# A change to a kernel

A Trainium2 kernel in Tile for eight cores. Each change is traced through the code before it is run; then its result is given, and at the end why.

## The inputs

From the reference program:

~~~python
kernel_name = 'mk_seq_postln_d1_jaxref_r8_0e9e3f'
~~~

The reference program's inputs, by name, type and shape, before any split over the cores:

~~~text
L0_attn_x: bfloat16 [4, 1024, 256]
L0_attn_Wq: bfloat16 [256, 2048]
L0_attn_Wk: bfloat16 [256, 512]
L0_attn_Wv: bfloat16 [256, 512]
L0_attn_Wo: bfloat16 [2048, 256]
L0_ffn_gate_w: bfloat16 [8, 256]
L0_ffn_w_up: bfloat16 [704, 256]
L0_ffn_w_gate: bfloat16 [704, 256]
L0_ffn_w_down: bfloat16 [256, 704]
L0_ffn_up_A: bfloat16 [8, 16, 256]
L0_ffn_up_B: bfloat16 [8, 704, 16]
L0_ffn_gate_A: bfloat16 [8, 16, 256]
L0_ffn_gate_B: bfloat16 [8, 704, 16]
L0_ffn_down_A: bfloat16 [8, 16, 704]
L0_ffn_down_B: bfloat16 [8, 256, 16]
~~~

## The kernel

This version passes the check below.

~~~python
from contextlib import ExitStack
import ml_dtypes
import numpy as np
import concourse.bass as bass
import concourse.tile as tile
from concourse import mybir
BF = mybir.dt.bfloat16
F32 = mybir.dt.float32
U32 = mybir.dt.uint32
H16 = mybir.dt.float16
ACT = mybir.ActivationFunctionType
ALU = mybir.AluOpType
AX = mybir.AxisListType
EN = mybir.EngineType
SCALE = 1.0 / float(np.sqrt(128.0))
NEG = -1e30
EPS = 1e-5
def input_shard_spec():
    return {"L0_attn_x": (("core_a", "core_b"), None, None)}
def _masks():
    r = np.arange(128)[:, None] % 64
    j = np.arange(64)[None, :]
    cur = np.where(j <= r, 0.0, NEG)
    prev = np.where(j > r, 0.0, NEG)
    none = np.full((128, 64), NEG)
    even = np.concatenate([cur, prev], 1)
    odd = np.concatenate([prev, cur], 1)
    first = np.concatenate([cur, none], 1)
    norm = np.concatenate([even, even, odd, odd], 1)
    firsts = np.concatenate([np.concatenate([first, first, odd, odd], 1), norm], 0)
    return norm.astype(ml_dtypes.bfloat16), firsts.astype(ml_dtypes.bfloat16)
def kernel(tc, ins, outs):
    nc = tc.nc
    x = ins["L0_attn_x"][0]
    Wq, Wk, Wv, Wo = (ins["L0_attn_" + n] for n in ("Wq", "Wk", "Wv", "Wo"))
    g = lambda n: ins["L0_ffn_" + n]
    out = outs[0][:, :, :].flatten_outer_dims()
    pid = nc.partition_id()
    par = pid % 2
    norm, firsts = _masks()
    c_mask = nc.inline_tensor(norm, name="c_mask")
    c_first = nc.inline_tensor(firsts, name="c_first")
    c_ident = nc.inline_tensor(np.eye(128).astype(ml_dtypes.bfloat16), name="c_ident")
    c_ident2 = nc.inline_tensor(np.tile(np.eye(64), (2, 2)).astype(ml_dtypes.bfloat16), name="c_ident2")
    c_identh = nc.inline_tensor(np.eye(128).astype(np.float16), name="c_identh")
    c_identf = nc.inline_tensor(np.eye(128).astype(np.float32), name="c_identf")
    c_iota = nc.inline_tensor(np.tile((np.arange(128) // 16)[None, :], (128, 1)).astype(np.float16), name="c_iota")
    osel = np.zeros((8, 2, 8), np.float32)
    for p in range(8):
        osel[p, :, p ^ 1] = 1.0
    c_osel = nc.inline_tensor(osel.reshape(16, 8), name="c_osel")
    groups = [list(range(8))]
    with ExitStack() as es:
        P1 = es.enter_context(tc.tile_pool(name="p1", bufs=1))
        W = es.enter_context(tc.tile_pool(name="work", bufs=2))
        W3 = es.enter_context(tc.tile_pool(name="work3", bufs=3))
        PB = es.enter_context(tc.tile_pool(name="psb", bufs=2, space=bass.MemoryType.PSUM))
        PS = es.enter_context(tc.tile_pool(name="pss", bufs=4, space=bass.MemoryType.PSUM))
        def big():
            return PB.tile([128, 1024], F32, name="big", tag="big")
        def small(dt=F32):
            return PS.tile([128, 512 if dt == F32 else 1024], dt, name="small" + str(dt)[-4:], tag="small")
        es.enter_context(tc.manual_schedule(engines={EN.PE, EN.Activation, EN.DVE, EN.Pool}))
        xs = P1.tile([128, 5, 256], BF, name="xs")
        ident = P1.tile([128, 128], BF, name="ident")
        ident2 = P1.tile([128, 128], BF, name="ident2")
        wk = P1.tile([128, 2, 512], BF, name="wk")
        wq = P1.tile([128, 2, 2048], BF, name="wq")
        wv = P1.tile([128, 2, 512], BF, name="wv")
        maskf = P1.tile([128, 512], BF, name="maskf")
        mask = P1.tile([128, 512], BF, name="mask")
        identh = P1.tile([128, 128], H16, name="identh")
        warm = P1.tile([128, 512], BF, name="warm")
        nc.vector.memset(warm[:], 0.0)
        tiny = P1.tile([128, 1], F32, name="tiny")
        nc.vector.memset(tiny[:], 0.0)
        Wr = lambda w: w.rearrange("(c p) n -> p c n", p=128)
        nc.sync.dma_start(out=xs[:, 0, :], in_=x[384:512, :])
        nc.scalar.dma_start(out=ident[:], in_=c_ident[:, :])
        nc.sync.dma_start(out=xs[:, 1:5, :], in_=x[bass.ds(par * 512, 512), :].rearrange("(t p) d -> p t d", p=128))
        nc.scalar.dma_start(out=wk[:], in_=Wr(Wk[:, :]))
        nc.scalar.dma_start(out=wq[:, :, 0:512], in_=Wr(Wq[:, 0:512]))
        nc.scalar.activation(out=tiny[:], in_=tiny[:], func=ACT.Exp)
        nc.sync.dma_start(out=maskf[:], in_=c_first[bass.ds(par * 128, 128), :])
        nc.sync.dma_start(out=ident2[:], in_=c_ident2[:, :])
        nc.sync.dma_start(out=wq[:, :, 512:1024], in_=Wr(Wq[:, 512:1024]))
        nc.sync.dma_start(out=wv[:], in_=Wr(Wv[:, :]))
        nc.sync.dma_start(out=mask[:], in_=c_mask[:, :])
        nc.sync.dma_start(out=wq[:, :, 1024:1536], in_=Wr(Wq[:, 1024:1536]))
        nc.sync.dma_start(out=identh[:], in_=c_identh[:, :])
        nc.sync.dma_start(out=wq[:, :, 1536:2048], in_=Wr(Wq[:, 1536:2048]))
        ubs = P1.tile([64, 8, 11, 16], BF, name="ubs")
        gbs = P1.tile([64, 8, 11, 16], BF, name="gbs")
        for t, n in ((ubs, "up_B"), (gbs, "gate_B")):
            nc.sync.dma_start(out=t[:].rearrange("p e l r -> p e (l r)"),
                              in_=g(n).rearrange("e (p l) r -> p e (l r)", l=11))
        dbs = P1.tile([64, 8, 4, 16], BF, name="dbs")
        nc.sync.dma_start(out=dbs[:].rearrange("p e l r -> p e (l r)"),
                          in_=g("down_B").rearrange("e (p l) r -> p e (l r)", l=4))
        wo = P1.tile([128, 16, 256], BF, name="wo")
        nc.sync.dma_start(out=wo[:], in_=Wo[:, :].rearrange("(h p) n -> p h n", p=128))
        gws = P1.tile([8, 256], BF, name="gws")
        nc.sync.dma_start(out=gws[:], in_=g("gate_w")[:, :])
        wds = P1.tile([128, 3, 64], BF, name="wds")
        nc.sync.dma_start(out=wds[:, 0:2, :], in_=g("w_down")[:, 640:704].rearrange("(c p) h -> p c h", p=128))
        nc.sync.dma_start(out=wds[:, 2, :], in_=g("down_A").rearrange("e r h -> (e r) h")[:, 640:704])
        identf = P1.tile([128, 128], F32, name="identf")
        nc.sync.dma_start(out=identf[:], in_=c_identf[:, :])
        iota = P1.tile([128, 128], H16, name="iota")
        nc.sync.dma_start(out=iota[:], in_=c_iota[:, :])
        oselt = P1.tile([2, 8], F32, name="oselt")
        nc.sync.dma_start(out=oselt[:], in_=c_osel[bass.ds(pid * 2, 2), :])
        mhalf = P1.tile([128, 4], F32, name="mhalf")
        nc.gpsimd.memset(mhalf[:], -0.5)
        eb9 = P1.tile([2, 1], F32, name="eb9")
        nc.gpsimd.memset(eb9[:], float(np.e))
        def evac(e, o, i):
            if e == "a":
                nc.scalar.copy(out=o, in_=i)
            else:
                nc.vector.tensor_copy(out=o, in_=i)
        mm = nc.tensor.matmul
        wps = big()
        for _ in range(8):
            mm(wps[:, 0:512], warm[:, 0:128], warm[:], start=True, stop=True, skip_group_check=True)
        xT = P1.tile([128, 2, 640], BF, name="xT")
        for c in range(2):
            ps = small(BF)
            for t in range(5):
                nc.tensor.transpose(ps[:, t * 128:(t + 1) * 128], xs[:, t, c * 128:(c + 1) * 128], ident[:])
            evac("av"[c], xT[:, c, :], ps[:, 0:640])
        kT = P1.tile([128, 4, 832], H16, name="kT")
        vA = P1.tile([128, 4, 512], H16, name="vA")
        vB = P1.tile([128, 4, 512], H16, name="vB")
        qT = P1.tile([128, 4, 8, 4, 64], H16, name="qT")
        def kproj(h):
            def f(e):
                ps = small()
                for c in range(2):
                    mm(ps[:], wk[:, c, h * 128:(h + 1) * 128], xT[:, c, 128:640], start=c == 0, stop=c == 1)
                pv = ps[:].rearrange("p (m a j) -> p m a j", m=4, a=2)
                evac("a", kT[:, h, 0:256].rearrange("p (m j) -> p m j", m=4), pv[:, :, 0, :])
                evac("v", kT[:, h, 320:576].rearrange("p (m j) -> p m j", m=4), pv[:, :, 1, :])
            return f
        def khalo(e):
            ps = small()
            for h in range(4):
                for c in range(2):
                    mm(ps[:, h * 64:(h + 1) * 64], wk[:, c, h * 128:(h + 1) * 128], xT[:, c, 64:128],
                       start=c == 0, stop=c == 1)
            evac(e, kT[:, :, 256:320], ps[:, 0:256].rearrange("p (h j) -> p h j", h=4))
        def kpair(h, n):
            if n % 2 == 0:
                o, st = (n // 2) * 64, 256
            else:
                o, st = ((n - 1) // 2) * 64, 320
            return kT[:, h, o:o + 2 * st].rearrange("p (a b) -> p a b", a=2)[:, :, 0:64]
        def vproj(m):
            def f(e):
                ps = small()
                for c in range(2):
                    mm(ps[:], xT[:, c, (m + 1) * 128:(m + 2) * 128], wv[:, c, :], start=c == 0, stop=c == 1)
                if m >= 0:
                    evac(e, vA[:, m, :], ps[:])
                    nc.gpsimd.tensor_copy(out=vB[0:64, m, :], in_=vA[0:64, m, :])
                    if m < 3:
                        nc.gpsimd.tensor_copy(out=vB[64:128, m + 1, :], in_=vA[64:128, m, :])
                else:
                    evac(e, vB[64:128, 0, :], ps[64:128, :])
            return f
        def qproj(h, r):
            def f(e):
                hq = h * 4 + r
                ps = small()
                for c in range(2):
                    mm(ps[:], wq[:, c, hq * 128:(hq + 1) * 128], xT[:, c, 128:640], start=c == 0, stop=c == 1)
                o, i = qT[:, h, :, r, :], ps[:].rearrange("p (n j) -> p n j", n=8)
                if e == "a":
                    nc.scalar.mul(out=o, in_=i, mul=SCALE)
                else:
                    nc.vector.tensor_scalar(out=o, in0=i, scalar1=SCALE, scalar2=None, op0=ALU.mult)
            return f
        wuT = P1.tile([128, 2, 704], BF, name="wuT")
        wgT = P1.tile([128, 2, 704], BF, name="wgT")
        wdT = P1.tile([128, 6, 256], BF, name="wdT")
        daT = P1.tile([128, 6, 128], BF, name="daT")
        ubT = P1.tile([128, 704], BF, name="ubT")
        gbT = P1.tile([128, 704], BF, name="gbT")
        dbT = P1.tile([128, 256], BF, name="dbT")
        aaT = P1.tile([128, 2, 2, 128], BF, name="aaT")
        gwT = P1.tile([128, 2, 8], BF, name="gwT")
        nc.sync.dma_start_transpose(out=wuT[:], in_=g("w_up")[:, :])
        nc.sync.dma_start_transpose(out=wgT[:], in_=g("w_gate")[:, :])
        for i, n in enumerate(("up_A", "gate_A")):
            nc.sync.dma_start_transpose(out=aaT[:, i, :, :], in_=g(n).rearrange("e r h -> (e r) h"))
        nc.sync.dma_start_transpose(out=wdT[:, 0:5, :], in_=g("w_down")[:, 0:640])
        nc.sync.dma_start_transpose(out=daT[:, 0:5, :], in_=g("down_A").rearrange("e r h -> (e r) h")[:, 0:640])
        def prep_d(e):
            ps = small(BF)
            for o in (0, 64):
                for c in range(3):
                    nc.tensor.transpose(ps[o:o + 64, c * 128:(c + 1) * 128], wds[:, c, :], ident[:])
            evac(e, wdT[:, 5, :], ps[:, 0:256])
            evac(e, daT[:, 5, :], ps[:, 256:384])
        srs = {}
        def prep_b0(s, d, L):
            sr = P1.tile([64, L, 8, 16], BF, name="sr" + d.name)
            nc.gpsimd.tensor_copy(out=sr[:].rearrange("p l e r -> p e l r"), in_=s[:])
            srs[d.name] = sr
        def prep_b(d, L):
            def f(e):
                sr = srs[d.name]
                ps = small(BF)
                for l in range(L):
                    nc.tensor.transpose(ps[:, l * 64:(l + 1) * 64], sr[:, l, :, :].rearrange("p e r -> p (e r)"), ident[0:64, 0:64])
                evac(e, d[:].rearrange("p (q l) -> p q l", l=L), ps[:, 0:L * 64].rearrange("p (l q) -> p q l", l=L))
            return f
        def prep_g(e):
            ps = small(BF)
            for c in range(2):
                nc.tensor.transpose(ps[:, c * 8:(c + 1) * 8], gws[:, c * 128:(c + 1) * 128], ident[0:8, 0:8])
            evac(e, gwT[:], ps[:, 0:16].rearrange("p (c e) -> p c e", c=2))
        aT = P1.tile([128, 16, 512], H16, name="aT")
        units = [(hf, h) for hf in range(2) for h in range(4)]
        St, Nm, Ex, Sm, Pn_, PT_, O_ = ({} for _ in range(7))
        def att_s(u):
            hf, h = units[u]
            S = St[u] = big()
            for b in range(2):
                mk = maskf if (hf == 0 and b == 0) else mask
                hb = slice(b * 64, (b + 1) * 64)
                mm(S[:, b * 512:(b + 1) * 512], ident2[hb, :], mk[hb, :], start=True, stop=True, skip_group_check=True)
            for t in range(8):
                n, rp = hf * 4 + t // 2, t % 2
                mm(S[:, t * 128:(t + 1) * 128].rearrange("p (a b) -> p a b", a=2),
                   qT[:, h, n, rp * 2:rp * 2 + 2, :].rearrange("p a b -> p (a b)"),
                   kpair(h, n), start=False, stop=True, skip_group_check=True)
        def att_r(u):
            nm = Nm[u] = W3.tile([128, 8], F32, name="nm")
            nc.vector.tensor_reduce(out=nm[:], in_=St[u][:].rearrange("p (t k) -> p t k", t=8), axis=AX.X, op=ALU.max, negate=True)
        def att_x(u, a, b):
            if a == 0:
                Ex[u] = W3.tile([128, 8, 128], H16, name="Pt")
                Sm[u] = W3.tile([128, 8], F32, name="sm")
            for t in range(a, b):
                nc.scalar.activation(out=Ex[u][:, t, :], in_=St[u][:, t * 128:(t + 1) * 128], func=ACT.Exp,
                                     bias=Nm[u][:, t:t + 1], scale=1.0, accum_out=Sm[u][:, t:t + 1])
        def att_n(u, split=8):
            rc = W3.tile([128, 8], F32, name="rc")
            Pn = Pn_[u] = W3.tile([128, 8, 128], H16, name="Pn")
            nc.vector.reciprocal(out=rc[:], in_=Sm[u][:])
            for eng, ts in ((nc.vector, slice(split, 8)), (nc.gpsimd, slice(0, split))):
                if ts.start == ts.stop:
                    continue
                w = ts.stop - ts.start
                eng.tensor_tensor(out=Pn[:, ts, :], in0=Ex[u][:, ts, :],
                                  in1=rc[:, ts].unsqueeze(2).to_broadcast([128, w, 128]), op=ALU.mult)
        def att_t(u):
            pp = small(H16)
            for t in range(8):
                nc.tensor.transpose(pp[:, t * 128:(t + 1) * 128], Pn_[u][:, t, :], identh[:])
            PT = PT_[u] = W3.tile([128, 4, 256], H16, name="PT")
            nc.vector.tensor_copy(out=PT[:].rearrange("p a b -> p (a b)"), in_=pp[:])
        def att_v(u, es_="av"):
            hf, h = units[u]
            for b in range(2):
                O = small()
                for i in range(2):
                    n = hf * 4 + b * 2 + i
                    v = vA[:, (n - 1) // 2, :] if n % 2 else vB[:, n // 2, :]
                    mm(O[:, i * 256:(i + 1) * 256], v[:, h * 128:(h + 1) * 128], PT_[u][:, b * 2 + i, :], start=True, stop=True)
                n0 = hf * 4 + b * 2
                evac(es_[b], aT[:, h * 4:(h + 1) * 4, n0 * 64:(n0 + 2) * 64].rearrange("p r (n j) -> p n r j", n=2),
                     O[:].rearrange("p (n r j) -> p n r j", n=2, r=4))
        yh = P1.tile([128, 4, 256], H16, name="yh")
        yT = P1.tile([128, 2, 512], H16, name="yT")
        mT = P1.tile([128, 2, 512], H16, name="mT")
        md = P1.tile([128, 512], H16, name="md")
        m8 = P1.tile([128, 4, 8], F32, name="m8")
        lmx = P1.tile([2, 2], F32, name="lmx")
        both = P1.tile([2, 2, 2], F32, name="both")
        ones2 = P1.tile([2, 128], F32, name="ones2")
        nc.vector.memset(ones2[:], 1.0)
        ones1 = P1.tile([128, 1], F32, name="ones1")
        nc.vector.memset(ones1[:], 1.0)
        eb8 = P1.tile([128, 8], F32, name="eb8")
        nc.gpsimd.memset(eb8[:], float(np.e))
        eP = P1.tile([128, 4, 2], F32, name="eP")
        z = P1.tile([128, 2, 2, 512], BF, name="z")
        st = {}
        def ln_s(tag, r):
            n = r.shape[1]
            bs = W.tile([128, n, 6], F32, name="bs" + tag)
            for t in range(n):
                nc.vector.bn_stats(out=bs[:, t, :], in_=r[:, t, :])
            return bs
        def ln_t(tag, bs):
            n = bs.shape[1]
            ag = W.tile([128, n, 2], F32, name="ag" + tag)
            for t in range(n):
                nc.vector.bn_aggr(out=ag[:, t, :], in_=bs[:, t, :])
            ve = W.tile([128, n], F32, name="ve" + tag)
            nc.vector.tensor_scalar(out=ve[:], in0=ag[:, :, 1], scalar1=EPS, scalar2=None, op0=ALU.add)
            rs = W.tile([128, n], F32, name="rs" + tag)
            nc.gpsimd.tensor_tensor(out=rs[:], in0=ve[:], in1=mhalf[:, 0:n], op=ALU.pow)
            return ag, rs
        def ln_b(r, ag, rs, o, t):
            nc.vector.tensor_scalar(out=o, in0=r[:, t, :], scalar1=ag[:, t, 0:1], scalar2=rs[:, t:t + 1],
                                    op0=ALU.subtract, op1=ALU.mult)
        def wo_p(p, a, b):
            if a == 0:
                st["wo", p] = small()
            ps = st["wo", p]
            for hq in range(a, b):
                for t in range(2):
                    ts = slice((p * 2 + t) * 128, (p * 2 + t + 1) * 128)
                    mm(ps[:, t * 256:(t + 1) * 256], aT[:, hq, ts], wo[:, hq, :], start=hq == 0 and t == 0, stop=hq == 15,
                       skip_group_check=True)
        def post_a(p):
            r = W.tile([128, 2, 256], F32, name="r1")
            nc.vector.tensor_tensor(out=r[:], in0=st["wo", p][:].rearrange("p (t d) -> p t d", t=2),
                                    in1=xs[:, p * 2 + 1:p * 2 + 3, :], op=ALU.add)
            st["ln", p] = r
        def post_a1(p):
            st["bs", p] = ln_s("1", st["ln", p])
        def post_a2(p):
            st["ln", p] = (st["ln", p], *ln_t("1", st["bs", p]))
        def post_b(p):
            for t in range(2):
                ln_b(*st["ln", p], yh[:, p * 2 + t, :], t)
        def post_c(p):
            ps = small(H16)
            for t in range(2):
                for c in range(2):
                    nc.tensor.transpose(ps[:, c * 256 + t * 128:c * 256 + (t + 1) * 128], yh[:, p * 2 + t, c * 128:(c + 1) * 128], identh[:])
            nc.scalar.copy(out=yT[:, :, p * 256:(p + 1) * 256], in_=ps[:, 0:512].rearrange("p (c j) -> p c j", c=2))
        def post_d(p):
            ps = small()
            for t in range(2):
                ts = slice((p * 2 + t) * 128, (p * 2 + t + 1) * 128)
                for c in range(2):
                    mm(ps[:, t * 8:(t + 1) * 8], yT[:, c, ts], gwT[:, c, :], start=c == 0, stop=c == 1)
            i8 = W.tile([128, 2, 8], U32, name="i8")
            lg = ps[:, 0:16].rearrange("p (t e) -> p t e", t=2)
            for t in range(2):
                nc.vector.max(out=m8[:, p * 2 + t, :], in_=lg[:, t, :])
            for t in range(2):
                nc.vector.max_index(out=i8[:, t, :], in_max=m8[:, p * 2 + t, :], in_values=lg[:, t, :])
            idf = W.tile([128, 2, 2], F32, name="idf")
            nc.vector.tensor_copy(out=idf[:], in_=i8[:, :, 0:2])
            oh = W.tile([128, 4, 128], H16, name="oh")
            for t in range(2):
                for k in range(2):
                    nc.vector.tensor_scalar(out=oh[:, k * 2 + t, :], in0=iota[:], scalar1=idf[:, t, k:k + 1], scalar2=2.0,
                                            op0=ALU.is_equal, op1=ALU.mult)
            st["oh", p] = oh
        def post_e(p):
            oh = st["oh", p]
            hs = slice(p * 256, (p + 1) * 256)
            ps = small(H16)
            for i in range(4):
                nc.tensor.transpose(ps[:, i * 128:(i + 1) * 128], oh[:, i, :], identh[:])
            pt = small()
            for t in range(2):
                nc.tensor.transpose(pt[0:2, t * 128:(t + 1) * 128], m8[:, p * 2 + t, 0:2], identf[:])
            nc.scalar.copy(out=mT[:, :, hs], in_=ps[:, 0:512].rearrange("p (k j) -> p k j", k=2))
            nc.vector.tensor_tensor(out=md[:, hs], in0=mT[:, 1, hs], in1=mT[:, 0, hs], op=ALU.subtract)
            st["pt", p] = pt
        def post_m(p):
            nc.vector.tensor_reduce(out=lmx[:, p:p + 1], in_=st["pt", p][0:2, 0:256], axis=AX.X, op=ALU.max)
        def post_z(p):
            hs = slice(p * 256, (p + 1) * 256)
            ps = small()
            for i in range(2):
                for c in range(2):
                    mm(ps[:, i * 256:(i + 1) * 256], aaT[:, i, c, :], yT[:, c, hs], start=c == 0, stop=c == 1)
            pv = ps[:].rearrange("p (i j) -> p i j", i=2)
            for k, m in enumerate((mT[:, 0, hs], md[:, hs])):
                nc.vector.tensor_tensor(out=z[:, :, k, hs], in0=pv, in1=m.unsqueeze(1).to_broadcast([128, 2, 256]), op=ALU.mult)
        hT = P1.tile([128, 2, 2, 5, 256], BF, name="hT")
        hl = P1.tile([128, 2, 256], BF, name="hl")
        cP = P1.tile([128, 4, 2], F32, name="cP")
        ug = {}
        def up0(p, g):
            hs = slice(p * 256, (p + 1) * 256)
            if g < 2:
                t = big()
                ug[p, g] = (t[:, 0:512], t[:, 512:1024])
            else:
                ug[p, g] = (small()[:, :], small()[:, :])
            pairs = ((ug[p, g][0], wuT, ubT), (ug[p, g][1], wgT, gbT))
            for o, wT, _ in pairs:
                for jj in range(2):
                    j = g * 2 + jj
                    oo = o[:, jj * 256:(jj + 1) * 256]
                    for c in range(2):
                        if j < 5:
                            mm(oo, wT[:, c, j * 128:(j + 1) * 128], yT[:, c, hs], start=c == 0 and jj == 0, stop=c == 1, skip_group_check=True)
                        else:
                            for k in range(2):
                                mm(oo[k * 64:(k + 1) * 64, :], wT[:, c, 640:704], yT[:, c, hs], start=False, stop=c == 1, skip_group_check=True)
        def up0z(p, g):
            hs = slice(p * 256, (p + 1) * 256)
            for i, bT in enumerate((ubT, gbT)):
                o = ug[p, g][i]
                for jj in range(2):
                    j = g * 2 + jj
                    oo = o[:, jj * 256:(jj + 1) * 256]
                    if j < 5:
                        mm(oo, bT[:, j * 128:(j + 1) * 128], z[:, i, 0, hs], start=False, stop=True, skip_group_check=True)
                    else:
                        for k in range(2):
                            mm(oo[k * 64:(k + 1) * 64, :], bT[:, 640:704], z[:, i, 0, hs], start=False, stop=True, skip_group_check=True)
                        mm(oo[64:128, :], bT[:, 640:704], z[:, i, 1, hs], start=False, stop=True, skip_group_check=True)
        def up1(p, g):
            hs = slice(p * 256, (p + 1) * 256)
            for i, bT in enumerate((ubT, gbT)):
                for jj in range(2 if g < 2 else 1):
                    j = g * 2 + jj
                    mm(ug[p, g][i][:, jj * 256:(jj + 1) * 256], bT[:, j * 128:(j + 1) * 128], z[:, i, 1, hs],
                       start=False, stop=True, skip_group_check=True)
        def act(p, g, k):
            u, gg = ug[p, g]
            n = 256 if (g == 2 and k == 1) else 512
            su = W3.tile([128, 512], BF, name="su")
            nc.scalar.activation(out=su[:, 0:n], in_=u[:, 0:n], func=ACT.Silu)
            if g < 2:
                nc.vector.tensor_tensor(out=hT[:, p, k, g * 2:g * 2 + 2, :].rearrange("p a b -> p (a b)"), in0=gg, in1=su[:], op=ALU.mult)
            else:
                nc.vector.tensor_tensor(out=hT[:, p, k, 4, :], in0=gg[:, 0:256], in1=su[:, 0:256], op=ALU.mult)
                if k == 0:
                    nc.vector.tensor_tensor(out=hl[:, p, :], in0=gg[:, 256:512], in1=su[:, 256:512], op=ALU.mult)
        zk = P1.tile([128, 2, 2, 256], BF, name="zk")
        def down_a(p):
            hs = slice(p * 256, (p + 1) * 256)
            da = [small() for _ in range(2)]
            for k in range(2):
                for j in range(5):
                    mm(da[k][:, 0:256], daT[:, j, :], hT[:, p, k, j, :], start=j == 0, stop=False)
            for k in range(2):
                mm(da[k][:, 0:256], daT[k * 64:(k + 1) * 64, 5, :], hl[k * 64:(k + 1) * 64, p, :], start=False, stop=True)
            for k in range(2):
                nc.vector.tensor_tensor(out=zk[:, p, k, :], in0=da[k][:, 0:256], in1=mT[:, k, hs], op=ALU.mult)
        def down_b(p, t):
            ps = st["dn", p, t] = [small() for _ in range(2)]
            ts = slice(t * 128, (t + 1) * 128)
            for k in range(2):
                for j in range(5):
                    mm(ps[k][:, 0:256], hT[:, p, k, j, ts], wdT[:, j, :], start=j == 0, stop=False)
            for k in range(2):
                mm(ps[k][:, 0:256], hl[k * 64:(k + 1) * 64, p, ts], wdT[k * 64:(k + 1) * 64, 5, :], start=False, stop=False)
            for k in range(2):
                mm(ps[k][:, 0:256], zk[:, p, k, ts], dbT[:], start=False, stop=True)
        def down_c(p, t):
            ps = st["dn", p, t]
            tt = p * 2 + t
            r = W.tile([128, 1, 256], F32, name="r2")
            nc.vector.scalar_tensor_tensor(out=r[:, 0, :], in0=ps[1][:, 0:256], scalar=cP[:, tt, 1:2], in1=yh[:, tt, :], op0=ALU.mult, op1=ALU.add)
            nc.vector.scalar_tensor_tensor(out=r[:, 0, :], in0=ps[0][:, 0:256], scalar=cP[:, tt, 0:1], in1=r[:, 0, :], op0=ALU.mult, op1=ALU.add)
            st["l2", p, t] = (r, *ln_t("2", ln_s("2", r)))
        kproj(0)("a")
        khalo("v")
        for r in range(4):
            qproj(0, r)("av"[r % 2])
        att_s(0)
        att_r(0)
        kproj(1)("a")
        att_x(0, 0, 2)
        qproj(1, 0)("v")
        qproj(1, 1)("a")
        att_x(0, 2, 5)
        qproj(1, 2)("v")
        qproj(1, 3)("v")
        fill = [vproj(-1), vproj(0), vproj(1), kproj(2)] + [qproj(2, r) for r in range(4)]
        fill += [vproj(2), vproj(3), kproj(3)] + [qproj(3, r) for r in range(4)]
        fill += [prep_g, prep_b(ubT, 11), prep_b(gbT, 11), prep_b(dbT, 4), prep_d]
        def nf(e):
            if fill:
                fill.pop(0)(e)
        for i in range(8):
            if i > 1:
                att_t(i - 2)
            if i < 7:
                att_s(i + 1)
            if i > 0:
                att_n(i - 1, {1: 2, 6: 6, 7: 4}.get(i, 8))
            if i < 7:
                att_r(i + 1)
            if i == 4:
                wo_p(0, 0, 8)
            if i == 5:
                wo_p(0, 8, 12)
            if i == 6:
                post_a(0)
                post_a1(0)
                post_a2(0)
            if i == 7:
                post_b(0)
                wo_p(1, 0, 4)
            att_x(i, 5 if i == 0 else 0, 8 if i == 0 else 3)
            if i < 2:
                nf("v")
                nf("a")
            if i > 0:
                att_x(i, 3, 6)
            if i > 1:
                att_v(i - 2, "aa" if i == 7 else "av")
            if i == 5:
                wo_p(0, 12, 16)
            if i == 7:
                post_c(0)
            if i > 0:
                att_x(i, 6, 8)
            if i < 2:
                nf("v")
                nf("a")
                nf("v")
                nf("a")
                nf("v")
                if i == 0:
                    nf("a")
            else:
                nf("v" if i % 2 else "a")
            if i == 2:
                prep_b0(ubs, ubT, 11)
            if i == 3:
                prep_b0(gbs, gbT, 11)
                prep_b0(dbs, dbT, 4)
            if i == 7:
                post_d(0)
        nc.scalar.activation(out=tiny[:], in_=tiny[:], func=ACT.Silu)
        att_t(6)
        att_n(7, 4)
        wo_p(1, 4, 8)
        post_e(0)
        att_v(6, "aa")
        while fill:
            nf("a")
        post_z(0)
        att_t(7)
        up0(0, 0)
        att_v(7, "av")
        wo_p(1, 8, 12)
        up0z(0, 0)
        wo_p(1, 12, 16)
        post_a(1)
        post_a1(1)
        act(0, 0, 0)
        post_a2(1)
        up0(0, 1)
        up0z(0, 1)
        act(0, 1, 0)
        post_b(1)
        up1(0, 0)
        act(0, 0, 1)
        post_c(1)
        up0(0, 2)
        post_d(1)
        up0z(0, 2)
        act(0, 2, 0)
        up1(0, 1)
        act(0, 1, 1)
        post_e(1)
        up1(0, 2)
        act(0, 2, 1)
        up0(1, 0)
        post_z(1)
        post_m(0)
        post_m(1)
        def bcast2(v, o):
            dg = W.tile([2, 2], F32, name="dg")
            nc.vector.tensor_scalar(out=dg[:], in0=identf[0:2, 0:2], scalar1=v, scalar2=None, op0=ALU.mult)
            mm(o, ones2[:], dg[:], start=True, stop=True)
        nc.vector.tensor_tensor(out=both[:, 0, 0:1], in0=lmx[:, 0:1], in1=lmx[:, 1:2], op=ALU.max)
        up0z(1, 0)
        ps = small()
        bcast2(both[:, 0, 0:1], ps[:, 0:2])
        act(1, 0, 0)
        dP = P1.tile([128, 4, 2], F32, name="dP")
        nc.vector.tensor_tensor(out=dP[:], in0=m8[:, :, 0:2], in1=ps[:, 0:2].unsqueeze(1).to_broadcast([128, 4, 2]), op=ALU.subtract)
        nc.gpsimd.tensor_tensor(out=eP[:].rearrange("p t k -> p (t k)"), in0=eb8[:], in1=dP[:].rearrange("p t k -> p (t k)"), op=ALU.pow)
        down_a(0)
        up0(1, 1)
        up0z(1, 1)
        ps = small()
        for t in range(4):
            mm(ps[0:2, 0:1], eP[:, t, :], ones1[:], start=t == 0, stop=t == 3)
        nc.vector.tensor_copy(out=both[:, 0, 1:2], in_=ps[0:2, 0:1])
        every = P1.tile([2, 8, 2], F32, name="every")
        with tc.collective(replica_groups=groups, shared_outs=[every[:]], sems=1) as cc:
            (recv,) = cc.sems
            cc.remote_dma_broadcast_einops(every[:], both[:, 0, :], remote_sem=recv, repeat="R p f -> S p R f")
            act(1, 1, 0)
            up1(1, 0)
            act(1, 0, 1)
            up0(1, 2)
            up0z(1, 2)
            act(1, 2, 0)
            up1(1, 1)
            act(1, 1, 1)
            cc.wait_inc(recv, 16, acquire=[every[:]])
        ot = P1.tile([2, 2, 8], F32, name="ot")
        nc.vector.tensor_tensor(out=ot[:], in0=every[:].rearrange("p r f -> p f r"), in1=oselt[:].unsqueeze(1).to_broadcast([2, 2, 8]), op=ALU.mult)
        nc.vector.tensor_reduce(out=both[:, 1, :], in_=ot[:], axis=AX.X, op=ALU.add)
        dm = P1.tile([2, 1], F32, name="dm")
        nc.vector.tensor_scalar(out=dm[:], in0=both[:, 1, 0:1], scalar1=both[:, 0, 0:1], scalar2=80.0, op0=ALU.subtract, op1=ALU.min)
        fe = P1.tile([2, 1], F32, name="fe")
        nc.gpsimd.tensor_tensor(out=fe[:], in0=eb9[:], in1=dm[:], op=ALU.pow)
        up1(1, 2)
        act(1, 2, 1)
        tot = P1.tile([2, 1], F32, name="tot")
        nc.vector.scalar_tensor_tensor(out=tot[:], in0=both[:, 1, 1:2], scalar=fe[:], in1=both[:, 0, 1:2], op0=ALU.mult, op1=ALU.add)
        cf = P1.tile([2, 1], F32, name="cf")
        nc.vector.reciprocal(out=cf[:], in_=tot[:])
        mine = [P1.tile([128, 256], BF, name="mine%d" % t) for t in range(4)]
        allo = [P1.tile([128, 8, 256], BF, name="allo%d" % t) for t in range(4)]
        with tc.collective(replica_groups=groups, shared_outs=[a[:] for a in allo], sems=4) as cc:
            def send(p, t):
                tt = p * 2 + t
                ln_b(*st["l2", p, t], mine[tt][:], 0)
                cc.remote_dma_broadcast_einops(allo[tt][:], mine[tt][:], remote_sem=cc.sems[tt], repeat="R p f -> S p R f")
            down_b(0, 0)
            ps = small()
            bcast2(cf[:], ps[:, 0:2])
            nc.vector.tensor_tensor(out=cP[:], in0=eP[:], in1=ps[:, 0:2].unsqueeze(1).to_broadcast([128, 4, 2]), op=ALU.mult)
            down_c(0, 0)
            down_b(0, 1)
            down_c(0, 1)
            send(0, 0)
            down_a(1)
            send(0, 1)
            down_b(1, 0)
            down_c(1, 0)
            down_b(1, 1)
            down_c(1, 1)
            send(1, 0)
            send(1, 1)
            for tt in range(4):
                cc.wait_inc(cc.sems[tt], 16, acquire=[allo[tt][:]])
                nc.sync.dma_start(out=out[:, :].rearrange("(r t p) d -> t p r d", r=8, t=4)[tt], in_=allo[tt][:])
~~~

## The check

Each version is built for the chip and then run in the instruction-level simulator with its race detector on. The run must end, and the outputs must be finite and agree with the reference within bounds. A version can fail by a data race, a semaphore race, a deadlock, NaN or inf, wrong values, a read of memory that it has not written, or a refusal by the build. The simulator fills memory that was never written with NaN and refuses most reads of bytes that still belong to an earlier tile. Tile gives a tile its slot at its first write; tiles of one tag take their slots in the order in which the code first writes them, while other ready work may be reordered; a deadlock over slots is found when the kernel is built.

## Change 1, to the kernel above

~~~diff
--- before.py
+++ after.py
@@ -249,29 +249,33 @@
             rc = W3.tile([128, 8], F32, name="rc")
             Pn = Pn_[u] = W3.tile([128, 8, 128], H16, name="Pn")
             nc.vector.reciprocal(out=rc[:], in_=Sm[u][:])
-            for eng, ts in ((nc.vector, slice(split, 8)), (nc.gpsimd, slice(0, split))):
-                if ts.start == ts.stop:
-                    continue
+            for eng, ts in ((nc.gpsimd, slice(8 - split, 8)), (nc.vector, slice(0, 8 - split))):
                 w = ts.stop - ts.start
-                eng.tensor_tensor(out=Pn[:, ts, :], in0=Ex[u][:, ts, :],
-                                  in1=rc[:, ts].unsqueeze(2).to_broadcast([128, w, 128]), op=ALU.mult)
+                if w:
+                    eng.tensor_tensor(out=Pn[:, ts, :], in0=Ex[u][:, ts, :],
+                                      in1=rc[:, ts].unsqueeze(2).to_broadcast([128, w, 128]), op=ALU.mult)
         def att_t(u):
-            pp = small(H16)
+            pp = PT_[u] = small(H16)
             for t in range(8):
                 nc.tensor.transpose(pp[:, t * 128:(t + 1) * 128], Pn_[u][:, t, :], identh[:])
+        def att_e(u):
+            pp = PT_[u]
             PT = PT_[u] = W3.tile([128, 4, 256], H16, name="PT")
             nc.vector.tensor_copy(out=PT[:].rearrange("p a b -> p (a b)"), in_=pp[:])
-        def att_v(u, es_="av"):
+        def att_v(u):
             hf, h = units[u]
+            O_[u] = [small() for _ in range(2)]
             for b in range(2):
-                O = small()
                 for i in range(2):
                     n = hf * 4 + b * 2 + i
                     v = vA[:, (n - 1) // 2, :] if n % 2 else vB[:, n // 2, :]
-                    mm(O[:, i * 256:(i + 1) * 256], v[:, h * 128:(h + 1) * 128], PT_[u][:, b * 2 + i, :], start=True, stop=True)
+                    mm(O_[u][b][:, i * 256:(i + 1) * 256], v[:, h * 128:(h + 1) * 128], PT_[u][:, b * 2 + i, :], start=True, stop=True)
+        def att_g(u, es_="av"):
+            hf, h = units[u]
+            for b in range(2):
                 n0 = hf * 4 + b * 2
                 evac(es_[b], aT[:, h * 4:(h + 1) * 4, n0 * 64:(n0 + 2) * 64].rearrange("p r (n j) -> p n r j", n=2),
-                     O[:].rearrange("p (n r j) -> p n r j", n=2, r=4))
+                     O_[u][b][:].rearrange("p (n r j) -> p n r j", n=2, r=4))
         yh = P1.tile([128, 4, 256], H16, name="yh")
         yT = P1.tile([128, 2, 512], H16, name="yT")
         mT = P1.tile([128, 2, 512], H16, name="mT")
@@ -334,12 +338,14 @@
                 for c in range(2):
                     nc.tensor.transpose(ps[:, c * 256 + t * 128:c * 256 + (t + 1) * 128], yh[:, p * 2 + t, c * 128:(c + 1) * 128], identh[:])
             nc.scalar.copy(out=yT[:, :, p * 256:(p + 1) * 256], in_=ps[:, 0:512].rearrange("p (c j) -> p c j", c=2))
-        def post_d(p):
-            ps = small()
+        def post_d0(p):
+            ps = st["lg", p] = small()
             for t in range(2):
                 ts = slice((p * 2 + t) * 128, (p * 2 + t + 1) * 128)
                 for c in range(2):
                     mm(ps[:, t * 8:(t + 1) * 8], yT[:, c, ts], gwT[:, c, :], start=c == 0, stop=c == 1)
+        def post_d(p):
+            ps = st["lg", p]
             i8 = W.tile([128, 2, 8], U32, name="i8")
             lg = ps[:, 0:16].rearrange("p (t e) -> p t e", t=2)
             for t in range(2):
@@ -357,10 +363,10 @@
         def post_e(p):
             oh = st["oh", p]
             hs = slice(p * 256, (p + 1) * 256)
-            ps = small(H16)
+            sm = small()
+            ps, pt = sm[:, 0:256].bitcast(H16), sm[:, 256:512]
             for i in range(4):
                 nc.tensor.transpose(ps[:, i * 128:(i + 1) * 128], oh[:, i, :], identh[:])
-            pt = small()
             for t in range(2):
                 nc.tensor.transpose(pt[0:2, t * 128:(t + 1) * 128], m8[:, p * 2 + t, 0:2], identf[:])
             nc.scalar.copy(out=mT[:, :, hs], in_=ps[:, 0:512].rearrange("p (k j) -> p k j", k=2))
@@ -368,28 +374,31 @@
             st["pt", p] = pt
         def post_m(p):
             nc.vector.tensor_reduce(out=lmx[:, p:p + 1], in_=st["pt", p][0:2, 0:256], axis=AX.X, op=ALU.max)
-        def post_z(p):
+        def post_z0(p):
             hs = slice(p * 256, (p + 1) * 256)
-            ps = small()
+            ps = st["z", p] = small()
             for i in range(2):
                 for c in range(2):
                     mm(ps[:, i * 256:(i + 1) * 256], aaT[:, i, c, :], yT[:, c, hs], start=c == 0, stop=c == 1)
-            pv = ps[:].rearrange("p (i j) -> p i j", i=2)
+        def post_z(p):
+            hs = slice(p * 256, (p + 1) * 256)
+            pv = st["z", p][:].rearrange("p (i j) -> p i j", i=2)
             for k, m in enumerate((mT[:, 0, hs], md[:, hs])):
                 nc.vector.tensor_tensor(out=z[:, :, k, hs], in0=pv, in1=m.unsqueeze(1).to_broadcast([128, 2, 256]), op=ALU.mult)
         hT = P1.tile([128, 2, 2, 5, 256], BF, name="hT")
         hl = P1.tile([128, 2, 256], BF, name="hl")
         cP = P1.tile([128, 4, 2], F32, name="cP")
         ug = {}
-        def up0(p, g):
+        def up0(p, g, part=(0, 1)):
             hs = slice(p * 256, (p + 1) * 256)
-            if g < 2:
-                t = big()
-                ug[p, g] = (t[:, 0:512], t[:, 512:1024])
-            else:
-                ug[p, g] = (small()[:, :], small()[:, :])
-            pairs = ((ug[p, g][0], wuT, ubT), (ug[p, g][1], wgT, gbT))
-            for o, wT, _ in pairs:
+            if 0 in part:
+                if g < 2:
+                    t = big()
+                    ug[p, g] = (t[:, 0:512], t[:, 512:1024])
+                else:
+                    ug[p, g] = (small()[:, :], small()[:, :])
+            for i in part:
+                o, wT = ug[p, g][i], (wuT, wgT)[i]
                 for jj in range(2):
                     j = g * 2 + jj
                     oo = o[:, jj * 256:(jj + 1) * 256]
@@ -480,37 +489,39 @@
         for i in range(8):
             if i > 1:
                 att_t(i - 2)
+            if i > 0:
+                att_n(i - 1, {1: 2, 6: 4}.get(i, 8))
+            if i > 1:
+                att_e(i - 2)
             if i < 7:
                 att_s(i + 1)
+                att_r(i + 1)
+            att_x(i, 5 if i == 0 else 0, 8 if i == 0 else 3)
+            if i < 2:
+                nf("v")
+                nf("a")
+            if i == 6:
+                post_a(0)
+                post_a1(0)
+            if i == 7:
+                post_a2(0)
             if i > 0:
-                att_n(i - 1, {1: 2, 6: 6, 7: 4}.get(i, 8))
-            if i < 7:
-                att_r(i + 1)
+                att_x(i, 3, 8)
+            if i > 1:
+                att_v(i - 2)
+            if i == 7:
+                post_b(0)
+                post_c(0)
+            if i > 1:
+                att_g(i - 2, "aa" if i > 5 else "av")
             if i == 4:
                 wo_p(0, 0, 8)
             if i == 5:
                 wo_p(0, 8, 12)
-            if i == 6:
-                post_a(0)
-                post_a1(0)
-                post_a2(0)
-            if i == 7:
-                post_b(0)
-                wo_p(1, 0, 4)
-            att_x(i, 5 if i == 0 else 0, 8 if i == 0 else 3)
-            if i < 2:
-                nf("v")
-                nf("a")
-            if i > 0:
-                att_x(i, 3, 6)
-            if i > 1:
-                att_v(i - 2, "aa" if i == 7 else "av")
-            if i == 5:
                 wo_p(0, 12, 16)
             if i == 7:
-                post_c(0)
-            if i > 0:
-                att_x(i, 6, 8)
+                wo_p(1, 0, 4)
+                post_d0(0)
             if i < 2:
                 nf("v")
                 nf("a")
@@ -520,66 +531,71 @@
                 if i == 0:
                     nf("a")
             else:
-                nf("v" if i % 2 else "a")
+                nf("v")
             if i == 2:
                 prep_b0(ubs, ubT, 11)
             if i == 3:
                 prep_b0(gbs, gbT, 11)
                 prep_b0(dbs, dbT, 4)
-            if i == 7:
-                post_d(0)
-        nc.scalar.activation(out=tiny[:], in_=tiny[:], func=ACT.Silu)
         att_t(6)
         att_n(7, 4)
+        att_e(6)
+        nc.scalar.activation(out=tiny[:], in_=tiny[:], func=ACT.Silu)
+        post_d(0)
+        post_z0(0)
         wo_p(1, 4, 8)
+        att_v(6)
+        att_g(6, "aa")
+        att_t(7)
+        att_e(7)
         post_e(0)
-        att_v(6, "aa")
-        while fill:
-            nf("a")
+        up0(0, 0, (0,))
+        att_v(7)
+        att_g(7, "aa")
         post_z(0)
-        att_t(7)
-        up0(0, 0)
-        att_v(7, "av")
+        post_m(0)
         wo_p(1, 8, 12)
+        up0(0, 0, (1,))
         up0z(0, 0)
         wo_p(1, 12, 16)
         post_a(1)
         post_a1(1)
+        post_a2(1)
         act(0, 0, 0)
-        post_a2(1)
         up0(0, 1)
         up0z(0, 1)
+        post_b(1)
+        post_c(1)
         act(0, 1, 0)
-        post_b(1)
         up1(0, 0)
+        up0(0, 2, (0,))
+        post_d0(1)
+        post_d(1)
         act(0, 0, 1)
-        post_c(1)
-        up0(0, 2)
-        post_d(1)
+        up0(0, 2, (1,))
+        post_z0(1)
+        up1(0, 1)
+        post_e(1)
+        act(0, 1, 1)
         up0z(0, 2)
+        post_z(1)
         act(0, 2, 0)
-        up1(0, 1)
-        act(0, 1, 1)
-        post_e(1)
+        post_m(1)
+        up0(1, 0)
         up1(0, 2)
         act(0, 2, 1)
-        up0(1, 0)
-        post_z(1)
-        post_m(0)
-        post_m(1)
         def bcast2(v, o):
             dg = W.tile([2, 2], F32, name="dg")
             nc.vector.tensor_scalar(out=dg[:], in0=identf[0:2, 0:2], scalar1=v, scalar2=None, op0=ALU.mult)
             mm(o, ones2[:], dg[:], start=True, stop=True)
         nc.vector.tensor_tensor(out=both[:, 0, 0:1], in0=lmx[:, 0:1], in1=lmx[:, 1:2], op=ALU.max)
-        up0z(1, 0)
         ps = small()
         bcast2(both[:, 0, 0:1], ps[:, 0:2])
-        act(1, 0, 0)
+        up0z(1, 0)
         dP = P1.tile([128, 4, 2], F32, name="dP")
         nc.vector.tensor_tensor(out=dP[:], in0=m8[:, :, 0:2], in1=ps[:, 0:2].unsqueeze(1).to_broadcast([128, 4, 2]), op=ALU.subtract)
         nc.gpsimd.tensor_tensor(out=eP[:].rearrange("p t k -> p (t k)"), in0=eb8[:], in1=dP[:].rearrange("p t k -> p (t k)"), op=ALU.pow)
-        down_a(0)
+        act(1, 0, 0)
         up0(1, 1)
         up0z(1, 1)
         ps = small()
@@ -591,6 +607,7 @@
             (recv,) = cc.sems
             cc.remote_dma_broadcast_einops(every[:], both[:, 0, :], remote_sem=recv, repeat="R p f -> S p R f")
             act(1, 1, 0)
+            down_a(0)
             up1(1, 0)
             act(1, 0, 1)
             up0(1, 2)
~~~

### Trace

**1. Hunks in order.**
- `att_n`: Pool now takes `slice(8 - split, 8)` and DVE `slice(0, 8 - split)` of `Pn`.
- `att_t`/`att_e`: the transposes and the evacuation are split; `PT_[u]` first holds the PSUM tile `pp`, then the SBUF tile.
- `att_v`/`att_g`: both `small` tiles are written first, held in `O_[u]`, and evacuated into `aT` later.
- `post_d0`/`post_d` and `post_z0`/`post_z`: the same split, through `st["lg", p]` and `st["z", p]`.
- `post_e`: one `small` tile `sm` holds both the fp16 transposes (bitcast, first 1 KiB) and the fp32 `pt` (second 1 KiB).
- `up0`: gains `part`, so the up half and the gate half can be issued apart.
- Loop and tail: reordered; `while fill` removed; `down_a(0)` moves into the first collective. The new `att_n` splits are `{1: 2, 6: 4}`.

**2. `att_n`.** With split 2, Pool takes 6:8 and DVE 0:6. With split 4, they take 4:8 and 0:4. With split 8, Pool takes 0:8 and DVE has `w` 0, skipped by `if w:`. The union is always 0:8 and disjoint. All operands are in SBUF, so Pool is legal.

**3. Names before use.** `O_` already exists among the seven dictionaries. `att_e(i-2)` follows `att_t(i-2)`, and `att_v(i-2)` follows `att_e`, so `PT_[u]` is the SBUF tile when the matmul reads it. In the tail the order is `att_t(6)`, `att_e(6)`, `att_v(6)`, `att_g(6)`, and likewise for 7. `att_t(7)` follows `att_n(7, 4)`. The transposes at i read `Pn` of unit i-2, written at i-1, and `Pn` has three buffers.

**4. Is `fill` empty without `while fill`?** The list holds 8 + 7 + 5 = 20 entries. Trip 0 pops 2 + 5 + 1 = 8, trip 1 pops 7, making 15. Trips 2 to 6 pop `prep_g`, ubT, gbT, dbT and `prep_d`; trip 7 finds nothing. The `prep_b(ubT)` pop at i=3 follows `prep_b0` at i=2; gbT at i=4 and dbT at i=5 follow `prep_b0` at i=3. The removal changes nothing.

**5. `aT` before `wo_p`.** At i=4, `wo_p(0, 0, 8)` needs units 0 and 1, evacuated at i=2 and 3. At i=5, 8:12 needs unit 2 (i=4) and 12:16 needs unit 3, whose `att_g(3)` precedes it in that trip. `wo_p(1, 0, 4)` at i=7 needs unit 4 (i=6). Then 4:8 needs unit 5 (i=7), 8:12 follows `att_g(6)`, and 12:16 follows `att_g(7)`. All are written first.

**6. Layer norm and router order.** `post_a(0)` and `post_a1(0)` run at i=6 after all 16 heads; `post_a2(0)` runs at i=7 before `post_b(0)`, then `post_c(0)`, then `post_d0(0)`. `gwT` came at i=2. `post_d(0)` gives `oh` before `post_e(0)`; `post_e` writes `mT` and `md` before `post_z(0)`. For p=1 the order is the same: `post_b`, `post_c`, `post_d0`, `post_d`, `post_z0`, `post_e`, `post_z`, `post_m`. Both `post_m` calls precede the maximum over `lmx`.

**7. `post_e` in one bank.** The fp16 part is 512 × 2 = 1024 bytes; `pt` is 256 × 4 = 1024 bytes. Together they fill 2 KiB exactly and do not overlap. Does a later transpose spoil an earlier one? The Trainium skill's PSUM page states that clearing the bits over a zero region leaves data alone, and that 1- or 2-byte transposes overwrite without accumulating. The 128-element fp16 runs are even and 4-byte aligned, so each element lands in place. The fp32 transposes write new columns, and nothing accumulates there.

Could ACT's `mT` copy collide with DVE's `post_m` on that bank? The DVE line for `md` reads `mT`, so it waits for the copy, and `post_m` follows it in DVE order; same-bank accesses of two engines in one tensor are also serialized by Tile. The bitcast has to widen the last dimension to 512 elements; its definition is not printed. Its byte count fits.

**8. `small` slots (4), through the loop.** At i=5 the live tiles are wo0 plus two O tiles, with one fill tile after `att_g`. At i=7, O5a, O5b and the `post_c` tile make three; after `att_g` come wo1 and lg0.

**9. `small` slots in the tail.** wo1, lg0 and pp6 make three. pp6 goes at `att_e(6)`, lg0 at `post_d(0)`. z0 arrives, then O6a and O6b: wo1, z0, O6a, O6b make four. `att_g(6)` frees two; pp7 comes and goes; sm0 makes three.

Then `att_v(7)` writes O7a (four) and O7b, a fifth tile. Is this a deadlock? PE stops at the first write of O7b. On ACT, `att_g(7)` with b=0 reads only O7a, whose two matmuls precede O7b on PE; ACT ahead of it has only the Silu on `tiny`, `att_g(6)` and the `mT` copy, none waiting for O7b. On DVE, `post_z(0)` frees z0 and `post_m(0)` frees sm0, and neither reads anything from `att_v(7)`, as `att_g(7, "aa")` is all on ACT. Three independent releases can run while PE waits, so no cycle forms.

As a cross-check on per-engine ordering, the unchanged kernel's `post_e(1)` has pt0, u02, g02 and its `ps` live when `pt` is first written, with the freeing ACT copy later in the code. That is also five.

**10. Slots after that.** wo1 goes at `post_a(1)`. u02 is first written in `up0(0, 2, (0,))`, lg1 next, g02 only in part 1. lg1 is freed by `post_d(1)` on DVE, which depends on no later PE work. Then u02, g02, z1 and sm1 make four; `post_z(1)` and `post_m(1)` free two and `act(0, 2, 1)` the rest. Inside the collective, `down_a(0)` holds two and `up0(1, 2)` two: four, with the `zk` multiplies freeing the first pair.

**11. `up0` parts and big slots.** Each half is its own 512-column bank, and each half's first matmul has `start` at `c == 0 and jj == 0`. The part-1 tuple is read from `ug` made in part 0. `up0(0, 0, (0,))` takes a big slot after `att_x` has drained S6. `up0(1, 0)` needs (0,0), last read by `act(0, 0, 1)`, earlier in the code; `up0(1, 1)` needs (0,1), last read by `act(0, 1, 1)`, also earlier.

**12. k=0 before k=1.** Each `up1(0, g)` follows `act(0, g, 0)` and precedes `act(0, g, 1)`: g=0, 1 and 2 all hold. `up0z(0, g)` follows `post_z(0)`, and `up0z(1, 0)` follows `post_z(1)`.

**13. `down_a(0)` in the collective.** It reads `hT`, `hl` and `mT` of p=0, finished before; `zk` is first read in `down_b(0, 0)` later. It touches neither `both` nor `every`, so the exchange's semaphore count of 16 is untouched.

**14. Weighing.** No step leaves a fault standing. The riskiest new access is the fifth live tile O7b, closed by the ACT copy of O7a and by `post_z(0)`, neither of which waits for it. Next is the shared bank in `post_e`, closed by the disjoint halves and the `md` dependence on `mT`. The remaining doubt is the unprinted bitcast. The forecast is a pass.

Verdict before the run: it passes the check (chance of passing: 85 in 100).

### Result

The version passed the check.

## Why change 1 passed

A near version deadlocked:

~~~text
concourse.bass_interp.DeadlockException: Deadlock detected!
Tile smallat16_994 (needed by I-995, InstMatmult from kernel.py::368) is waiting for a slot of tag 'small' of pool 'pss' (bufs=4); all of that tag's slots are held by smallat32_864, smallat32_951, smallat32_952, smallat32_985.
If the tiles on a line above must be live at the same time, raise bufs= for their tag or give some of them another tag.
Core 0, ins I-996, InstMatmult from kernel.py::368 deadlocked waiting for instruction I-995, InstMatmult from kernel.py::368 to start in instruction I-996
[cut]
~~~

From that version to this one:

~~~diff
--- before.py
+++ after.py
@@ -364,8 +364,8 @@
             oh = st["oh", p]
             hs = slice(p * 256, (p + 1) * 256)
-            ps = small(H16)
+            sm = small()
+            ps, pt = sm[:, 0:256].bitcast(H16), sm[:, 256:512]
             for i in range(4):
                 nc.tensor.transpose(ps[:, i * 128:(i + 1) * 128], oh[:, i, :], identh[:])
-            pt = small()
             for t in range(2):
                 nc.tensor.transpose(pt[0:2, t * 128:(t + 1) * 128], m8[:, p * 2 + t, 0:2], identf[:])
@@ -554,4 +554,5 @@
         att_g(7, "aa")
         post_z(0)
+        post_m(0)
         wo_p(1, 8, 12)
         up0(0, 0, (1,))
@@ -580,5 +581,4 @@
         post_z(1)
         act(0, 2, 0)
-        post_m(0)
         post_m(1)
         up0(1, 0)
~~~

The change passes because at `post_e(1)` its tile is the fourth of tag `small`, not the fifth: u02, g02 and the `post_z0(1)` tile are live, and `post_m(0)` right after `post_z(0)` has already freed the `post_e(0)` tile.

In the near version `post_m(0)` stood after `act(0, 2, 0)`. The message's waiting instruction is the `oh` transpose at kernel.py::368, needing smallat16_994. The message does not name the holders' roles, but counting the tiles and instructions of the code between the printed numbers makes them pt0 (864), u02 and g02 (951, 952) and z1 (985). Each release lay behind that transpose: `post_m(0)` and `post_z(1)` follow the `md` subtract on DVE, which needs `mT` from this very tile, and the Silu of `act(0, 2, 1)` follows the `mT` copy on ACT. That is a cycle, found while building.

By the count, the early `post_m(0)` breaks it. Merging `ps` and `pt` into `sm` with the late `post_m(0)` would still leave sm0, u02, g02 and z1 ahead of sm1 (not run). The merge saves a fifth tile at `pt`.

The kernel before change 1 also read pt0 late, but there z1 was first written after `post_e(1)`. The deciding rule, four slots per tag and first writes in code order, with PE, ACT, DVE and Pool held to the written order, is the code's `bufs=4` and `tc.manual_schedule` with the check's text.

On a chip. No chip run of this version is shown, and a pass in the simulator leaves that open.

The trace in hindsight. The forecast was right. Step 10 decided it: "u02, g02, z1 and sm1 make four" recounts to four, resting on step 9's note that `post_m(0)` frees sm0. Step 14 ranks O7b as riskiest and does not single out the early `post_m(0)`, though step 10's slot count covers that place. O7b, fifth in step 9, is rightly closed by the ACT copy of O7a. Step 7's bitcast rested on an unprinted definition; the pass settles that it builds and gives right values in the simulator.

To carry over. When producers of one PSUM tag are moved ahead of their consumers, count the live tiles at each first write, and check that a read freeing an old tile is not queued behind work that needs the new one.
